# A change to a kernel

A Trainium2 kernel in raw Bass. Each change is traced through the code before it is run; then its result is given, and at the end why.

## The inputs

From the reference program:

~~~python
kernel_name = 'mk_adj_preln_d2_adj_r2_505a44'
~~~

The reference program's inputs, by name, type and shape:

~~~text
x: float32 [4096, 256]
adj: float32 [4096, 4096]
L0_gnn_weight: float32 [256, 256]
L0_gnn_bias: float32 [256]
L0_gnn_node_w: float32 [256, 1]
L0_gnn_edge_w: float32 [256, 256]
L1_gnn_W: float32 [256, 256]
~~~

## The kernel

This version passes the check below. Parts that the changes do not touch are left out, as marked.

~~~python
import math
from contextlib import ExitStack
import concourse.bass as bass
from concourse import mybir
P = 128
ALU = mybir.AluOpType
ACT = mybir.ActivationFunctionType
F32 = mybir.dt.float32
BF16 = mybir.dt.bfloat16
F16 = mybir.dt.float16
I32 = mybir.dt.int32
AX = mybir.AxisListType.X
RMAX = bass.bass_isa.ReduceOp.max
RADD = bass.bass_isa.ReduceOp.add
LN_EPS = 1e-5
EPS = 1e-10
CLIP = 1.0 - 1e-7
CLIP32 = 1.0 - 2.0 ** -23
ATCLIP = 0.5 * math.log((1.0 + CLIP32) / (1.0 - CLIP32))
NEG_BIG = -9000000000000000.0
GB = 4
SLOTS = 16
BPW = 3
TILES = 5
MAIN = 4
OCT = 8
SPILL = 2
def gnn_program(nc, x, adj, weight, bias, node_w, edge_w, W1, out):
    N, D = x.shape
    NB = N // P
    NG = NB // GB
    assert NG % 2 == 0 and NG >= 4
    KD = D // P
    DY = D + 1
    DYP = DY + 3
    CH = 512
    NCH = N // CH
    WORK = 30240
    P0_AT = 25600
    KEY = 256
    BITS = N // KEY
    UNITS = 2
    HALVES = 4
    UW = N // UNITS
    GT = GB * TILES
    EW = TILES * P
    EXP = 127 + 8
    MASK = -(1 << 23)
    TPC = CH // P
    table_h = nc.dram_tensor("table_h", [N, D], F32, kind="Internal").ap()
    table_y = nc.dram_tensor("table_y", [N, DYP], F32, kind="Internal").ap()
    rows = lambda t: t.rearrange("(b p) d -> p b d", p=P)
    x_r, out_r, th_r, ty_r = rows(x), rows(out), rows(table_h), rows(table_y)
    with ExitStack() as ctx:
        def sb(name, shape, dt=F32):
            return ctx.enter_context(nc.sbuf_tensor(name, shape, dt))
        def sem(name):
            return ctx.enter_context(nc.semaphore(name))
        bank = [ctx.enter_context(nc.psum_tensor(f"bank{i}", [P, CH], F32)) for i in range(8)]
# ... lines 60 to 65 left out
        GXW = 3 * D // 2
# ... lines 67 to 83 left out
        fs = sb("fs", [P, TILES, D])
# ... lines 85 to 100 left out
        def barrier(eng):
            n = bars.get(eng, 0) + 1
            bars[eng] = n
            eng.drain().then_inc(bar, 1)
            eng.wait_ge(bar, 5 * n)
        def staged(eng, body, begun=0, beside=None):
            for n in range(begun, NG + 3):
                stage = lambda d: (n - d, (n - d) % 2) if 0 <= n - d < NG else None
                body(stage(0), stage(1), stage(2), stage(3))
                if beside:
                    beside(n)
# ... lines 112 to 114 left out
            def __init__(self, t):
                self.var = sem(f"{t}_var")
                self.sqrt = sem(f"{t}_sqrt")
                self.rstd = sem(f"{t}_rstd")
                self.h = sem(f"{t}_h")
                self.t = sem(f"{t}_t")
                self.hT = sem(f"{t}_hT")
                self.prod = sem(f"{t}_prod")
                self.prod_used = sem(f"{t}_prod_used")
                self.all = [self.var, self.sqrt, self.rstd, self.h, self.t, self.hT, self.prod, self.prod_used]
        class Back:
            def __init__(self, t):
# ... lines 127 to 133 left out
                self.u = sem(f"{t}_u")
                self.us = sem(f"{t}_us")
                self.o = sem(f"{t}_o")
                self.out = sem(f"{t}_out")
                self.all = [*self.front.all, self.sq, self.sq1, self.gm, self.ysz, *self.ys.values(), self.tyo, self.u, self.us,
                            self.o, self.out]
        f0 = Front("f0")
        f0.x_in = [sem(f"f0_x_in{g}") for g in range(NG)]
        bf = Back("bk")
        def front_stats(d, f, src, g):
            for b in range(GB):
                d.bn_stats(stats[:, b, :], src[:, b, :])
            d.drain()
            for b in range(GB):
                d.bn_aggr(mv[:, b, :], stats[:, b, :])
            d.drain().then_inc(f.var, 1)
        def front_scale(d, f, g):
            d.wait_ge(f.sqrt, g + 1)
            d.reciprocal(rstd[:, :], std[:, :])
            d.drain()
            d.scalar_tensor_tensor(nmr[:, :], mv[:, :, 0], -1.0, rstd[:, :], ALU.mult, ALU.mult)
            d.drain().then_inc(f.rstd, 1)
        def front_std(a, f, g):
            a.wait_ge(f.var, g + 1)
            a.activation(std[:, :], mv[:, :, 1], ACT.Sqrt, bias=eps_t[:, 0:1])
            a.drain().then_inc(f.sqrt, 1)
        def front_norm(a, f, src, g, k):
            a.wait_ge(f.rstd, g + 1)
            a.wait_ge(f.t, GB * (g + 1))
            for b in range(GB):
                a.activation(hs[:, k, b, :], src[:, b, :], ACT.Relu, bias=nmr[:, b:b + 1],
                             scale=rstd[:, b:b + 1]).then_inc(f.h, 1)
        def front_transpose(t, f, g, k):
            t.wait_ge(f.hT, g + 1)
            for b in range(GB):
                t.wait_ge(f.h, GB * g + b + 1)
                for c in range(KD):
                    last = t.transpose(bank[b // 2][:, ((b % 2) * KD + c) * P:((b % 2) * KD + c + 1) * P],
                                       hs[:, k, b, c * P:(c + 1) * P], ident[:, :])
                last.then_inc(f.t, 1)
        def front_hT(d, f, g, k):
            d.wait_ge(f.prod, GB * (g + 1))
            for j in range(GB // 2):
                d.wait_ge(f.t, GB * (g + 2) + 2 * j + 2)
                d.tensor_copy(hT[:, k, 2 * j:2 * j + 2, :, :].rearrange("p b c n -> p (b c n)"), bank[j][:, :])
            d.drain().then_inc(f.hT, 1)
        def front_product(t, f, rhs, n, g, k):
            t.wait_ge(f.hT, g + 2)
            t.wait_ge(f.prod_used, g + 1)
            for b in range(GB):
                for c in range(KD):
                    last = t.matmul(bank[2 + b][:, 0:n], hT[:, k, b, c, :], rhs[:, c, 0:n],
                                    start=(c == 0), stop=(c == KD - 1))
                last.then_inc(f.prod, 1)
# ... lines 188 to 190 left out
        MEAN, VAR, STD, RSTD, NMR = (cs(k) for k in range(15, 20))
        BATCHES = ((0, 1, 2, 3), (4, 5, 6), (7,))
        span = lambda i: slice(BATCHES[i][0] * GB, BATCHES[i][-1] * GB + GB)
        def norm_stats(d, g):
            for b in range(GB):
                d.bn_stats(stats[:, b, :], x1[:, g * GB + b, :])
            d.drain()
            for b in range(GB):
                n = g * GB + b
                d.bn_aggr(col[:, 15:17, n:n + 1].rearrange("p a b -> p (a b)"), stats[:, b, :])
            d.drain()
        def norm_scale(d, f, i):
            d.wait_ge(f.sqrt, i + 1)
            d.reciprocal(RSTD[:, span(i)], STD[:, span(i)])
            d.drain()
            d.scalar_tensor_tensor(NMR[:, span(i)], MEAN[:, span(i)], -1.0, RSTD[:, span(i)], ALU.mult, ALU.mult)
            d.drain().then_inc(f.rstd, 1)
        def norm_root(a, f, i):
            a.wait_ge(f.var, i + 1)
            a.activation(STD[:, span(i)], VAR[:, span(i)], ACT.Sqrt, bias=eps_t[:, 0:1])
            a.drain().then_inc(f.sqrt, 1)
            a.wait_ge(f.rstd, i + 1)
        def norm_rows(a, f, g):
            for n in range(g * GB, g * GB + GB):
                a.activation(hsA[:, n, :], x1[:, n, :], ACT.Relu, bias=NMR[:, n:n + 1],
                             scale=RSTD[:, n:n + 1]).then_inc(f.h, 1)
        def norm_transposes(t, f, g):
            if g:
                t.wait_ge(f.hT, g)
            for b in range(GB):
                t.wait_ge(f.h, g * GB + b + 1)
                for c in range(KD):
                    last = t.transpose(bank[b // 2][:, ((b % 2) * KD + c) * P:((b % 2) * KD + c + 1) * P],
                                       hsA[:, g * GB + b, c * P:(c + 1) * P], ident[:, :])
                if b % 2:
                    last.then_inc(f.t, 1)
        def norm_columns(d, f, g):
            if g >= 2:
                d.wait_ge(f.prod, GB * (g - 1))
            for j in range(GB // 2):
                d.wait_ge(f.t, GB // 2 * g + j + 1)
                d.tensor_copy(hT[:, g % 2, 2 * j:2 * j + 2, :, :].rearrange("p b c n -> p (b c n)"), bank[j][:, :])
            d.drain().then_inc(f.hT, 1)
        def norm_squares(d, B, g):
            d.wait_ge(B.front.h, GB * (g + 1))
            for b in range(GB):
                n = g * GB + b
                d.tensor_tensor_reduce(out=fs[:, b, :], in0=hsA[:, n, :], in1=hsA[:, n, :], scale=1.0, scalar=0.0,
                                       op0=ALU.mult, op1=ALU.add, accum_out=S1[:, n:n + 1])
            d.drain().then_inc(B.sq1, 1)
# ... lines 241 to 274 left out
        A = {n: sem("ga_" + n) for n in (
            "hn", "staged", "stage_free", "setT", "setTc", "adj", "x", "done", "gT", "gTc", "scores",
            "masked", "max", "exp", "weights", "pt", "ptc", "agg", "aggc", "aggT", "aggTc", "proj")}
        def ga_sp(e):
            e.dma_start(hn, th_r).then_inc(A["hn"], 16)
            with e.Fori(0, NB) as i:
                e.wait_ge(A["done"], i + 1)
                e.dma_start(ad, adj[bass.ds(i * P, P), :]).then_inc(A["adj"], 16)
                e.dma_start(xr, x[bass.ds(i * P, P), :]).then_inc(A["x"], 16)
            e.wait_ge(A["done"], NB + 1)
# ... lines 285 to 341 left out
                def add_chunk(c):
                    t.wait_ge(A["ptc"], NCH * i + c + 1)
                    for q in range(TPC):
                        n = c * TPC + q
                        last = t.matmul(bank[5][:, 0:D], pt[:, c % 2, q * P:(q + 1) * P], hn[:, n, :],
                                        start=(n == 0), stop=(n == NB - 1))
                    return last
# ... lines 349 to 384 left out
        SPILL_AT = 24400
# ... lines 386 to 449 left out
        L = {n: sem("fa_" + n) for n in (
# ... lines 451 to 498 left out
        def load_block(e, n, k):
            if isinstance(n, int) and n < 2:
                rows_n = adj[n * P:(n + 1) * P, :]
            else:
                e.wait_ge(L["conv"], UNITS * (n - 1))
                rows_n = adj[bass.ds(n * P, P), :]
            e.dma_start(adu[:, k, :, :].rearrange("p h n -> p (h n)"), rows_n).then_inc(L["adj"][k], 16)
        EARLY = GB + 2
        def fast_load(e):
            with e.Fori(0, (NB - EARLY) // 2) as j:
                for n in range(2):
                    load_block(e, 2 * j + EARLY + n, n)
        def unit_conv(a, g, k, u):
            b, h = u // UNITS, u % UNITS
            a.wait_ge(L["adj"][b % 2], 16 * (2 * g + b // 2 + 1))
            a.wait_ge(L["pack"], UNITS * GB * g + UNITS * b + h + 1)
            a.activation(abf[:, u % HALVES, :], adu[:, b % 2, h, :], ACT.Copy,
                         accum_out=cnt[:, k, b, h:h + 1]).then_inc(L["conv"], 1)
        def early_act(a):
            def beside(n):
                if 1 <= n <= UNITS * GB:
                    unit_conv(a, 0, 0, n - 1)
                if n == NG + 2:
                    for u in range(HALVES):
                        unit_conv(a, 1, 1, u)
            return beside
# ... lines 525 to 527 left out
                def conv(u, group):
                    if group:
                        g, k = group
                        if u == 0 and not (isinstance(g, int) and g < 2):
                            a.wait_ge(L["nv"], g - 1)
                        unit_conv(a, g, k, u)
                ahead = (wd[0] + 1, 1 - wd[1]) if wd and not (isinstance(wd[0], int) and wd[0] + 1 >= NG) else None
                def ott(b):
                    if at_:
                        g, k = at_
                        if b == 0:
                            a.wait_ge(L["otp"], g + 1)
                        a.wait_ge(L["ott"], GB * g + b + 1)
                        a.activation(ot[:, b * TILES:(b + 1) * TILES, :],
                                     t6b[:, 0:EW].rearrange("p (q n) -> p q n", q=TILES),
                                     ACT.Copy).then_inc(L["otc"], 1)
                def aggregate(b):
                    if ag_:
                        g, k = ag_
                        a.wait_ge(L["agg"], GB * g + b + 2 * GB + 1)
                        a.wait_ge(L["proj"], GB * g + b + 1)
                        a.activation(aT[:, b % 2, :, :].rearrange("p c n -> p (c n)"), bank[4 + b % 2][:, 0:D],
                                     ACT.Copy).then_inc(L["aggc"], 1)
# ... lines 551 to 616 left out
        def fast_flag(p):
            p.wait_ge(L["flag1"], 1)
            p.partition_all_reduce(badc[:, 1:2], badc[:, 0:1], P, RMAX)
            p.drain()
            p.tensor_copy(flag[:, :], badc[:, 1:2])
            p.drain().then_inc(s_flag, 1)
        def general_path(eng, *parts):
            eng.wait_ge(s_flag, 1)
            f = eng.value_load(flag[0:1, 0:1], min_val=0, max_val=1)
            with eng.If(f > 0):
                for part in parts:
                    barrier(eng)
                    if part:
                        part(eng)
                eng.nop()
            with eng.Else():
                eng.nop()
        BY_DVE = GT - 10
        EB = (3, 4, 5)
        def unit_pack(t, g, u, banks):
            b, h = u // UNITS, u % UNITS
            into = bank[banks[b % 2]]
            if h == 0:
                t.wait_ge(L["key"], GB * g + b + 1)
                t.matmul(into[:, 0:KEY], idb, iokb, start=True, stop=False)
            t.wait_ge(L["conv"], UNITS * GB * g + UNITS * b + h + 1)
            for m in range(BITS // UNITS):
                mm = h * BITS // UNITS + m
                last = t.matmul(into[:, 0:KEY], wid[:, mm, :], abf[:, u % HALVES, m * KEY:(m + 1) * KEY],
                                start=False, stop=(mm == BITS - 1))
            last.then_inc(L["pack"], 1)
        def early_pe(t):
            t.wait_ge(s_const, 1)
            t.sem_inc(L["pack"], HALVES)
            def beside(n):
                if 2 <= n <= UNITS * GB + 1:
                    unit_pack(t, 0, n - 2, (6, 7))
            return beside
# ... lines 655 to 658 left out
                def pack(u):
                    if wd:
                        unit_pack(t, wd[0], u, (0, 1))
# ... lines 662 to 674 left out
                def ott(b):
                    if at_:
                        g, k = at_
                        if b == 0 and not ag_:
                            t.wait_ge(s_restfree, NG + 2)
                        if b == 0:
                            t.wait_ge(L["x1"], GB * g + GB)
                        t.wait_ge(L["otc"], GB * g + b + 1)
                        for q in range(TILES):
                            last = t.transpose(t6b[:, q * P:(q + 1) * P], am[:, k, b, q * P:(q + 1) * P], idb)
                        last.then_inc(L["ott"], 1)
# ... lines 686 to 803 left out
            def beside(n):
                if n == 6:
                    keys(d, 0, 0, 0, (6, 7))
                if n == NG + 1:
                    keys(d, 0, 0, 1, (6, 7))
                if n == NG + 2:
                    d.drain()
                    d.tensor_reduce(cs(0)[:, 0:1], logit[:, :], AX, ALU.max)
                    d.drain().then_inc(s_red, 1)
                    edge_list(d, 0, 0, None)
# ... lines 814 to 923 left out
            def by_slot(g, k):
                d.drain()
                e, r = ee[:, 0, :], ee[:, 1, :]
                then(d, d.tensor_copy(e3[:, :, 0], e))
                d.tensor_tensor(pr, bc(iok[:, 0:SLOTS], [P, GB, SLOTS], 1),
                                bc(nv[:, k, :], [P, GB, SLOTS], 2), ALU.is_ge)
                then(d, d.tensor_tensor(r, e, e3[:, :, 0], ALU.subtract))
                then(d, d.tensor_copy(e3[:, :, 1], r))
                then(d, d.tensor_tensor(e3[:, :, 2], r, e3[:, :, 1], ALU.subtract))
                d.tensor_tensor(oe, bc(oh[:, k, :, :], [P, GT, 3, SLOTS], 2),
                                bc(e3[:, :, 0:3], [P, GT, 3, SLOTS], 3), ALU.mult)
                d.drain().then_inc(L["ohe"], 1)
            def row_max(g, k):
                d.wait_ge(L["es"], g + 1)
                then(d, d.scalar_tensor_tensor(es, pr, -1e30, es_sums, ALU.mult, ALU.add))
                then(d, d.tensor_reduce(sm[:, 0, :], es, AX, ALU.max))
                d.tensor_scalar(sm[:, 1, :], sm[:, 0, :], -1.0, None, ALU.mult)
                then(d, d.tensor_copy(m3[:, :, 0], sm[:, 0, :]))
                d.drain().then_inc(L["smax"], 1)
                then(d, d.tensor_tensor(sm[:, 4, :], sm[:, 0, :], m3[:, :, 0], ALU.subtract))
                then(d, d.tensor_copy(m3[:, :, 1], sm[:, 4, :]))
                d.tensor_tensor(m3[:, :, 2], sm[:, 4, :], m3[:, :, 1], ALU.subtract)
                d.drain().then_inc(L["m3"], 1)
# ... lines 947 to 960 left out
            def new_x(g, k, b):
                d.wait_ge(L["xb"], g + 1)
                d.wait_ge(L["proj"], GB * g + b // 2 * 2 + 4)
                d.scalar_tensor_tensor(x1[:, at(g * GB + b), :],
                                       bank[7 - b // 2][:, b % 2 * D:(b % 2 + 1) * D], sm[:, 3, b:b + 1],
                                       xr2[:, k, b, :], ALU.mult, ALU.add).then_inc(L["x1"], 1)
# ... lines 967 to 1035 left out
        def ask(d):
            asked[0] += 1
            d.drain().then_inc(s_asked, 1)
            d.wait_ge(s_answered, asked[0])
        def pose(d):
            asked[0] += 1
            d.drain().then_inc(s_asked, 1)
        def hear(d):
            d.wait_ge(s_answered, asked[0])
        def answer(a, o_, i_, func, then_func=None):
            answered[0] += 1
            a.wait_ge(s_asked, answered[0])
            a.activation(o_, i_, func)
            a.drain().then_inc(s_answered, 1)
            if then_func is not None:
                a.activation(tab[:, :], eps_t[:, :], then_func)
        def then(d, ins):
            d.drain()
        def root(d, i_):
            d.tensor_scalar(i_, i_, EPS * EPS, None, ALU.max)
            ask(d)
        def artanh_first(d, i_, y, u, t):
            then(d, d.tensor_scalar(y, i_, CLIP, None, ALU.min))
            then(d, d.tensor_scalar(u, y, -1.0, 1.0, ALU.mult, ALU.add))
            then(d, d.reciprocal(t, u))
            then(d, d.scalar_tensor_tensor(y, y, 2.0, t, ALU.mult, ALU.mult))
            d.tensor_scalar(u, y, 1.0, None, ALU.add)
        def artanh_second(d, o_, y, u, t):
            then(d, d.tensor_scalar(u, u, 1.0, None, ALU.subtract))
            then(d, d.tensor_scalar(t, u, 0.0, None, ALU.is_equal))
            d.tensor_tensor(u, u, t, ALU.add)
            then(d, d.tensor_tensor(o_, o_, t, ALU.add))
            then(d, d.reciprocal(t, u))
            then(d, d.scalar_tensor_tensor(o_, o_, 0.5, t, ALU.mult, ALU.mult))
            then(d, d.tensor_tensor(o_, o_, y, ALU.mult))
# ... lines 1071 to 1084 left out
        def lengths_act(a, part):
            if part == 0:
                answer(a, XN, S1, ACT.Sqrt, ACT.Ln)
            if part == 1:
                answer(a, ATH, T2, ACT.Ln, ACT.Sqrt)
        EARLY_M, LATE_M = slice(0, 20), slice(20, NB)
# ... lines 1091 to 1112 left out
        def mobius_act(a, c, phase):
            if phase == 0:
                answer(a, MN[:, c], S2[:, c], ACT.Sqrt, ACT.Tanh)
            if phase == 1:
                answer(a, TH[:, c], Z[:, c], ACT.Tanh, ACT.Sqrt)
# ... lines 1118 to 1122 left out
        M = {n: sem("gm_" + n) for n in ("y", "adj", "adj_used", "t", "tc", "nom", "nomc", "alpha")}
        def gm_sp(e):
            e.dma_start(yr, ty_r).then_inc(M["y"], 16)
            with e.Fori(0, NB) as i:
                e.wait_ge(M["t"], NCH * (i + 1))
                e.wait_ge(M["alpha"], i + 1)
                e.dma_start(ad2, adj[bass.ds(i * P, P), :]).then_inc(M["adj"], 16)
        def gm_pe(t):
            t.sem_inc(M["t"], NCH)
            t.wait_ge(M["y"], 16)
            with t.Fori(0, NB) as i:
                t.wait_ge(M["adj"], 16 * (i + 1))
                t.wait_ge(M["nomc"], i + 1)
                def add_chunk(c):
                    t.wait_ge(M["tc"], NCH * i + c + 1)
                    for q in range(TPC):
                        n = c * TPC + q
                        last = t.matmul(bank[5][:, 0:DY], at2[:, c % 2, q * P:(q + 1) * P], yr[:, n, 0:DY],
                                        start=(n == 0), stop=(n == NB - 1))
                    return last
                for c in range(NCH):
                    for q in range(TPC):
                        n = c * TPC + q
                        last = t.transpose(bank[3 + c % 2][:, q * P:(q + 1) * P], ad2[:, n * P:(n + 1) * P],
                                           ident[:, :])
                    last.then_inc(M["t"], 1)
                    if c:
                        add_chunk(c - 1)
                add_chunk(NCH - 1).then_inc(M["nom"], 1)
        def gm_act(a):
            a.sem_inc(M["nomc"], 1)
            with a.Fori(0, NB) as i:
                for c in range(NCH):
                    a.wait_ge(M["t"], NCH * (i + 1) + c + 1)
                    a.activation(at2[:, c % 2, :], bank[3 + c % 2][:, :], ACT.Copy).then_inc(M["tc"], 1)
                a.wait_ge(M["nom"], i + 1)
                a.activation(nom[:, bass.ds(i, 1), :], bank[5][:, 0:DY], ACT.Copy)
                a.drain().then_inc(M["nomc"], 1)
        def gm_dve(d):
            d.sem_inc(M["alpha"], 1)
            with d.Fori(0, NB) as i:
                d.wait_ge(M["adj"], 16 * (i + 1))
                d.tensor_reduce(alpha[:, bass.ds(i, 1)], ad2, AX, ALU.add).then_inc(M["alpha"], 1)
            d.wait_ge(M["nomc"], NB + 1)
            with d.Fori(0, NB) as i:
                squares(d, i)
                d.drain()
        def squares(d, n):
            v = nom[:, at(n), 0:D]
            d.scalar_tensor_tensor(fs[:, 0, :], v, 0.0, v, ALU.max, ALU.mult, accum_out=SP[:, at(n)])
            d.scalar_tensor_tensor(fs[:, 1, :], v, 0.0, v, ALU.min, ALU.mult, accum_out=SN[:, at(n)])
        assert nom_end <= WORK
        MW, SW = MAIN * P, SPILL * P
        CW = MW + SW
        gtm, o = arena(nom_end, OCT * MAIN, DYP)
        gtm = gtm.rearrange("p (k q) d -> p k q d", k=OCT)
        gts, o = arena(o, 2 * SPILL, DYP)
        gts = gts.rearrange("p (k q) d -> p k q d", k=2)
        otf, o = arena(o, 2 * (MAIN + SPILL), P)
        otf = otf.rearrange("p (k q) n -> p k q n", k=2)
        iow2, o = arena(o, MW, dt=F16)
        idb2, o = arena(o, P, dt=BF16)
        mm2, o = arena(o, 2, CW, dt=BF16)
        mm1, o = arena(o, CW, dt=BF16)
        assert o <= SPILL_AT, o
        nva, o = arena(SPILL_AT, NB)
        total, o = arena(o, NB)
        over, o = arena(o, NB)
        shift, o = arena(o, NB)
        place, o = arena(o, NB)
        spill_first, o = arena(o, NB)
        spill_last, o = arena(o, NB)
        part, o = arena(o, 2, NB)
        parts, o = arena(o, NB, 2, dt=BF16)
        found, o = arena(o, OCT)
        spill_idx, o = arena(o, OCT)
        move, o = arena(o, NB, SW, dt=BF16)
        assert o <= WORK, o
        spill_ix = spill_idx.bitcast(I32)
        F = {n: sem("fm_" + n) for n in (
            "const",
            "m",
            "t",
            "tc",
            "nom",
            "nomc",
            "u",
            "us",
            "o",
            "o_pool",
            "out")}
        F["main"] = [sem(f"fm_main{k}") for k in range(OCT)]
        F["spill"] = [sem(f"fm_spill{k}") for k in range(2)]
        X = {n: sem("sx_" + n) for n in ("counts", "total", "places", "move_dve", "move_pool", "found", "idx")}
        def spill_counts(d):
            d.tensor_tensor(nva, last_e[:, :], first_e[:, :], ALU.subtract)
            d.drain().then_inc(X["counts"], 1)
        def spill_totals(p):
            p.wait_ge(X["counts"], 1)
            p.partition_all_reduce(total, nva, P, RADD)
            p.drain().then_inc(X["total"], 1)
        def spill_places(d):
            by_oct = lambda v: v.rearrange("p (o b) -> p o b", b=OCT)
            d.wait_ge(X["total"], 1)
            d.memset(shift, 0.0)
            then(d, d.tensor_scalar(over, total, float(MW), 0.0, ALU.subtract, ALU.max))
            for b in range(1, OCT):
                then(d, d.tensor_tensor(by_oct(shift)[:, :, b], by_oct(shift)[:, :, b - 1],
                                        by_oct(over)[:, :, b - 1], ALU.add))
            d.tensor_tensor(place, shift, over, ALU.add)
            d.tensor_scalar(spill_first, first_e[:, :], float(MW), float(MW), ALU.max, ALU.subtract)
            d.tensor_scalar(spill_last, last_e[:, :], float(MW), float(MW), ALU.max, ALU.subtract)
            d.drain()
            then(d, d.scalar_tensor_tensor(bad[:, :], place, float(SW), bad[:, :], ALU.is_gt, ALU.max))
            d.tensor_tensor(spill_first, spill_first, shift, ALU.add)
            d.tensor_tensor(spill_last, spill_last, shift, ALU.add)
            d.tensor_reduce(badc[:, 0:1], bad[:, :], AX, ALU.max)
            d.tensor_scalar(place, shift, posc[:, 0:1], 1.0, ALU.add, ALU.add)
            d.tensor_scalar(over, over, posc[:, 0:1], None, ALU.is_gt)
            d.drain().then_inc(L["flag1"], 1)
            then(d, d.tensor_tensor(place, place, over, ALU.mult))
            d.tensor_scalar(place, place, 1.0, None, ALU.subtract)
            fifth = idx[:, :].rearrange("p (n q) -> p n q", q=TILES)[:, :, TILES - 1]
            d.tensor_scalar(part[:, 0, :].bitcast(I32), fifth, 8, None, ALU.logical_shift_right)
            d.tensor_scalar(part[:, 1, :].bitcast(I32), fifth, KEY - 1, None, ALU.bitwise_and)
            d.drain().then_inc(X["places"], 1)
            for v in range(2):
                d.tensor_copy(parts[:, :, v], part[:, v, :].bitcast(I32))
        def spill_moves(v, blocks):
            for n in blocks:
                v.tensor_scalar(move[:, n, :], iow[:, 0:SW], place[:, n:n + 1], None, ALU.is_equal)
        def spill_pe(t):
            t.wait_ge(X["move_dve"], 1)
            t.wait_ge(X["move_pool"], 1)
            for o in range(NB // OCT):
                for q in range(SPILL):
                    for b in range(OCT):
                        n = o * OCT + b
                        last = t.matmul(bank[7][:, (o * SPILL + q) * 2:(o * SPILL + q) * 2 + 2],
                                        move[:, n, q * P:(q + 1) * P], parts[:, n, :],
                                        start=(b == 0), stop=(b == OCT - 1))
            last.then_inc(X["found"], 1)
        def spill_indices(d):
            got = bank[7][:, 0:2 * OCT].rearrange("p (n v) -> p n v", v=2)
            d.wait_ge(X["found"], 1)
            then(d, d.tensor_copy(found, got[:, :, 1]))
            then(d, d.scalar_tensor_tensor(found, got[:, :, 0], float(KEY), found, ALU.mult, ALU.add))
            d.tensor_copy(spill_ix, found)
            d.drain().then_inc(X["idx"], 1)
        def fm_pool(p):
            p.iota(iow2, pattern=[[1, MW]], base=0, channel_multiplier=0, allow_small_or_imprecise_dtypes=True)
            p.tensor_copy(idb2, ident[:, :])
            p.drain().then_inc(F["const"], 1)
            p.wait_ge(bf.tyo, 16 * NG)
            p.wait_ge(X["idx"], 1)
            for n in range(NB):
                o = n // OCT
                if n % OCT == 0:
                    if o >= 2:
                        p.wait_ge(F["nom"], OCT * o)
                        p.sem_inc(s_go, 1)
                    for q in range(SPILL):
                        m = o * SPILL + q
                        p.indirect_dma_start(gts[:, o % 2, q, :], None, table_y,
                                             bass.IndirectOffsetOnAxis(spill_ix[:, m:m + 1], 0)) \
                            .then_inc(F["spill"][o % 2], 16)
                p.wait_ge(F["nom"], n + 1)
                p.sem_inc(s_go, 1)
                for q in range(MAIN):
                    p.indirect_dma_start(gtm[:, n % OCT, q, :], None, table_y,
                                         bass.IndirectOffsetOnAxis(idx[:, n * TILES + q:n * TILES + q + 1], 0)) \
                        .then_inc(F["main"][n % OCT], 16)
        FIRST, THEN, LAST = slice(0, 20), slice(20, 28), slice(28, NB)
        AT_FIRST, AT_THEN, AT_OUT = 21, 29, 25
        def fm_dve(d):
            d.sem_inc(F["m"], 2)
            d.wait_ge(F["const"], 1)
            def mask(n):
                d.wait_ge(F["t"], n + 1)
                d.tensor_scalar(mm1[:, 0:MW], iow2, last_e[:, n:n + 1], None, ALU.is_lt)
                then(d, d.tensor_scalar(mm1[:, MW:CW], iow2[:, 0:SW], spill_last[:, n:n + 1], None, ALU.is_lt))
                d.scalar_tensor_tensor(mm2[:, n % 2, 0:MW], iow2, first_e[:, n:n + 1], mm1[:, 0:MW], ALU.is_ge, ALU.mult)
                d.scalar_tensor_tensor(mm2[:, n % 2, MW:CW], iow2[:, 0:SW], spill_first[:, n:n + 1], mm1[:, MW:CW],
                                       ALU.is_ge, ALU.mult)
                d.drain().then_inc(F["m"], 1)
            def measured(n):
                d.wait_ge(F["nomc"], n + 3)
                squares(d, n)
            for n in range(NB):
                mask(n)
                if n >= 2:
                    measured(n - 2)
                if 0 <= n - AT_FIRST < 4:
                    midpoint_dve(d, FIRST, n - AT_FIRST)
                if n - AT_FIRST == 3:
                    d.drain().then_inc(F["u"], 1)
                if 0 <= n - AT_OUT < 5:
                    for b in range(GB):
                        add_x(d, GB * (n - AT_OUT) + b, F["us"], F["o"])
                if 0 <= n - AT_THEN < 3:
                    midpoint_dve(d, THEN, n - AT_THEN)
            measured(NB - 2)
            midpoint_dve(d, THEN, 3)
            d.drain().then_inc(F["u"], 1)
            measured(NB - 1)
            for phase in range(4):
                midpoint_dve(d, LAST, phase)
            d.drain().then_inc(F["u"], 1)
            for n in range(LAST.start, NB):
                add_x(d, n, F["us"], F["o"])
        def add_x(d, n, ready, done):
            d.wait_ge(ready, n + 1)
            d.tensor_tensor(x1[:, n, :], nom[:, n, 0:D], x1[:, n, :], ALU.add).then_inc(done, 1)
        def scaled_relu(a, n, done):
            a.activation(nom[:, n, 0:D], nom[:, n, 0:D], ACT.Relu, scale=F3[:, n:n + 1]).then_inc(done, 1)
        def fm_out_pool(p):
            for n in range(THEN.start, THEN.stop):
                add_x(p, n, F["us"], F["o_pool"])
        def fm_out_sp(e):
            for g in range(NG):
                if GB * g < FIRST.stop:
                    e.wait_ge(F["o"], GB * (g + 1))
                elif GB * g < THEN.stop:
                    e.wait_ge(F["o_pool"], GB * (g + 1) - THEN.start)
                else:
                    e.wait_ge(F["o"], GB * (g + 1) - (THEN.stop - THEN.start))
                e.dma_start(out_r[:, grp(g), :], x1[:, grp(g), :]).then_inc(F["out"], 16)
            e.wait_ge(F["out"], 16 * NG)
        def fm_pe(t):
            t.sem_inc(F["t"], 2)
            t.sem_inc(F["nom"], 2 * GB)
            t.wait_ge(F["const"], 1)
            for n in range(NB):
                o = n // OCT
                t.wait_ge(F["m"], n + 3)
                t.wait_ge(F["tc"], n + 1)
                tb = bank[6 + n % 2][:, :].bitcast(BF16)
                for q in range(MAIN + SPILL):
                    last = t.transpose(tb[:, q * P:(q + 1) * P], mm2[:, n % 2, q * P:(q + 1) * P], idb2)
                last.then_inc(F["t"], 1)
                t.wait_ge(F["tc"], n + 3)
                t.wait_ge(F["nomc"], n + 1)
                if n % OCT == 0:
                    t.wait_ge(F["spill"][o % 2], 16 * SPILL * (o // 2 + 1))
                for q in range(SPILL):
                    t.matmul(bank[4 + n % 2][:, 0:DY], otf[:, n % 2, MAIN + q, :], gts[:, o % 2, q, 0:DY],
                             start=(q == 0), stop=False)
                t.wait_ge(F["main"][n % OCT], 16 * MAIN * (o + 1))
                for q in range(MAIN):
                    last = t.matmul(bank[4 + n % 2][:, 0:DY], otf[:, n % 2, q, :], gtm[:, n % OCT, q, 0:DY],
                                    start=False, stop=(q == MAIN - 1))
                last.then_inc(F["nom"], 1)
        def fm_act(a):
            a.sem_inc(F["tc"], 2)
            a.sem_inc(F["nomc"], 2)
            a.activation(tab[:, :], eps_t[:, :], ACT.Sqrt)
            for n in range(NB):
                a.wait_ge(F["t"], n + 3)
                a.wait_ge(F["nom"], n + 2 * GB - 1)
                a.activation(otf[:, n % 2, :, :],
                             bank[6 + n % 2][:, :].bitcast(BF16)[:, 0:CW].rearrange("p (q n) -> p q n", q=MAIN + SPILL),
                             ACT.Copy).then_inc(F["tc"], 1)
                if 0 <= n + 1 - AT_FIRST < 3:
                    midpoint_act(a, FIRST, n + 1 - AT_FIRST)
                if 0 <= n + 1 - AT_OUT < 5:
                    a.wait_ge(F["u"], 1)
                    for b in range(GB):
                        scaled_relu(a, GB * (n + 1 - AT_OUT) + b, F["us"])
                if 0 <= n + 1 - AT_THEN < 3:
                    midpoint_act(a, THEN, n + 1 - AT_THEN)
                if n == NB - 1:
                    a.wait_ge(F["u"], 2)
                    for b in range(GB):
                        scaled_relu(a, THEN.start + b, F["us"])
                a.wait_ge(F["nom"], n + 2 * GB + 1)
                a.activation(nom[:, n, :], bank[4 + n % 2][:, 0:DY], ACT.Copy)
                a.drain().then_inc(F["nomc"], 1)
            for b in range(GB):
                scaled_relu(a, THEN.start + GB + b, F["us"])
            for phase in range(3):
                midpoint_act(a, LAST, phase)
            a.wait_ge(F["u"], 3)
            for n in range(LAST.start, NB):
                scaled_relu(a, n, F["us"])
        SP, SN, F3 = cs(16), cs(17), cs(8)
        ALL = slice(0, NB)
        def midpoint_dve(d, c, phase):
            S0, DN, RD, WW, NN, TA, FF, S5, F3, U1, U2, U3 = (col[:, k, c] for k in range(12))
            S14, S4, SP, SN = (col[:, k, c] for k in range(14, 18))
            R14, R4, RP, RN = (col[:, k, c] for k in range(19, 23))
            den = nom[:, c, D]
            if phase == 0:
                d.drain()
                then(d, d.tensor_scalar(U1, den, 0.0, None, ALU.is_ge))
                d.tensor_tensor(S0, SP, SN, ALU.add)
                then(d, d.tensor_scalar(U1, U1, 2.0, -1.0, ALU.mult, ALU.add))
                then(d, d.tensor_tensor(DN, den, U1, ALU.mult))
                then(d, d.scalar_tensor_tensor(DN, DN, EPS, U1, ALU.max, ALU.mult))
                then(d, d.reciprocal(RD, DN))
                then(d, d.tensor_tensor(S4, S0, RD, ALU.mult))
                then(d, d.tensor_tensor(S4, S4, RD, ALU.mult))
                then(d, d.tensor_scalar(S14, S4, -1.0, 1.0, ALU.mult, ALU.add))
                d.tensor_scalar(S14, S14, EPS, None, ALU.max)
                pose(d)
            if phase == 1:
                hear(d)
                then(d, d.tensor_scalar(U2, R14, 1.0, None, ALU.add))
                then(d, d.reciprocal(WW, U2))
                then(d, d.tensor_tensor(NN, R4, WW, ALU.mult))
                then(d, d.tensor_scalar(NN, NN, EPS, None, ALU.max))
                artanh_first(d, NN, U1, U2, U3)
                pose(d)
            if phase == 2:
                hear(d)
                artanh_second(d, TA, U1, U2, U3)
                d.reciprocal(U1, NN)
                then(d, d.tensor_tensor(TA, TA, alpha[:, c], ALU.mult))
                d.tensor_tensor(U1, U1, WW, ALU.mult)
                then(d, d.tensor_scalar(TA, TA, ATCLIP, -ATCLIP, ALU.min, ALU.max))
                then(d, d.tensor_tensor(U1, U1, RD, ALU.mult))
                then(d, d.tensor_tensor(FF, TA, U1, ALU.mult))
                d.tensor_tensor(U1, FF, RP, ALU.mult)
                then(d, d.tensor_tensor(U2, FF, RN, ALU.mult))
                then(d, d.scalar_tensor_tensor(S5, U2, -1.0, U1, ALU.mult, ALU.max))
                then(d, d.tensor_scalar(NN, S5, EPS, None, ALU.max))
                d.reciprocal(U1, NN)
                pose(d)
                then(d, d.tensor_tensor(U1, U1, FF, ALU.mult))
            if phase == 3:
                hear(d)
                then(d, d.tensor_tensor(F3, TA, U1, ALU.mult))
        def midpoint_act(a, c, phase):
            S14, R14, NN, TA, U2 = slice(14, 18), slice(19, 23), 4, 5, 10
            if phase == 0:
                answer(a, col[:, R14, c], col[:, S14, c], ACT.Sqrt, ACT.Ln)
            if phase == 1:
                answer(a, col[:, TA, c], col[:, U2, c], ACT.Ln, ACT.Tanh)
            if phase == 2:
                answer(a, col[:, TA, c], col[:, NN, c], ACT.Tanh, ACT.Sqrt)
        SCALED_BY = {"dve": (0, 2, 4, 5, 7), "pool": (1, 3), "act": (6,)}
        def table_sp(e, B):
            for g in range(NG):
                by = [name for name in SCALED_BY if g in SCALED_BY[name]][0]
                e.wait_ge(B.ys[by], SCALED_BY[by].index(g) + 1)
                e.dma_start(ty_r[:, grp(g), :], ys[:, g, :, :]).then_inc(B.tyo, 16)
        def scale_rows(v, B, by, g):
            for b in range(GB):
                n = g * GB + b
                v.tensor_scalar(ys[:, g, b, 0:D], mx[:, n, :], GR[:, n:n + 1], None, ALU.mult)
            v.tensor_copy(ys[:, g, :, D], GM1[:, g * GB:g * GB + GB])
            v.drain().then_inc(B.ys[by], 1)
        def out_sp(e, B):
            for g in range(NG):
                e.wait_ge(B.o, GB * (g + 1))
                e.dma_start(out_r[:, grp(g), :], x1[:, grp(g), :]).then_inc(B.out, 16)
            e.wait_ge(B.out, 16 * NG)
        def table_pool(p, B):
            p.memset(ys[:, :, :, D:DYP], 0.0)
            p.drain().then_inc(B.ysz, 1)
            p.wait_ge(B.gm, 1)
            for g in SCALED_BY["pool"]:
                scale_rows(p, B, "pool", g)
        def second_early_act(a, B):
            for i in (0, 1):
                norm_root(a, B.front, i)
                for g in BATCHES[i]:
                    norm_rows(a, B.front, g)
        def second_act(a, B):
            f = B.front
            for g in range(NG):
                a.wait_ge(B.sq1, g + 1)
                for b in range(GB):
                    n = g * GB + b
                    a.wait_ge(f.prod, n + 1)
                    a.activation(mx[:, n, :], bank[2 + b][:, 0:D], ACT.Copy)
                    a.activation(hs[:, g % 2, b, :], bank[2 + b][:, 0:D], ACT.Square, accum_out=S2[:, n:n + 1])
                    if g == 5 and b == 1:
                        mobius_act(a, EARLY_M, 0)
                a.drain().then_inc(f.prod_used, 1)
                if g == 0:
                    norm_root(a, f, 2)
                    norm_rows(a, f, NG - 1)
                if g in (2, 3):
                    lengths_act(a, g - 2)
                if g == 5:
                    mobius_act(a, EARLY_M, 1)
            a.drain().then_inc(B.sq, 1)
            for phase in range(2):
                mobius_act(a, LATE_M, phase)
            a.wait_ge(B.gm, 2)
            a.wait_ge(B.ysz, 1)
            for g in SCALED_BY["act"]:
                for b in range(GB):
                    n = g * GB + b
                    a.activation(ys[:, g, b, 0:D], mx[:, n, :], ACT.Copy, scale=GR[:, n:n + 1])
                a.activation(ys[:, g, :, D], GM1[:, g * GB:g * GB + GB], ACT.Copy)
                a.drain().then_inc(B.ys["act"], 1)
        def out_act(a, B):
            for phase in range(3):
                midpoint_act(a, ALL, phase)
            a.wait_ge(B.u, 1)
            for n in range(NB):
                scaled_relu(a, n, B.us)
        def second_pe(t, B):
            f = B.front
            def product(g):
                t.wait_ge(f.hT, g + 1)
                if g:
                    t.wait_ge(f.prod_used, g)
                for b in range(GB):
                    for c in range(KD):
                        last = t.matmul(bank[2 + b][:, 0:D], hT[:, g % 2, b, c, :], w1[:, c, :],
                                        start=(c == 0), stop=(c == KD - 1))
                    last.then_inc(f.prod, 1)
            for g in range(NG):
                if g + 1 < NG:
                    norm_transposes(t, f, g + 1)
                product(g)
        def second_early_dve(d, B):
            for i in (0, 1):
                for g in BATCHES[i]:
                    norm_stats(d, g)
                d.drain().then_inc(B.front.var, 1)
                norm_scale(d, B.front, i)
            for g in range(6):
                norm_squares(d, B, g)
            norm_columns(d, B.front, 0)
        def second_dve(d, B, sparse):
            f = B.front
            norm_stats(d, NG - 1)
            d.drain().then_inc(f.var, 1)
            if sparse:
                spill_counts(d)
            norm_columns(d, f, 1)
            norm_squares(d, B, 6)
            norm_columns(d, f, 2)
            norm_scale(d, f, 2)
            if sparse:
                spill_places(d)
            norm_columns(d, f, 3)
            norm_squares(d, B, NG - 1)
            lengths_dve(d, 0)
            norm_columns(d, f, 4)
            lengths_dve(d, 1)
            if sparse:
                spill_moves(d, range(0, 8))
            norm_columns(d, f, 5)
            lengths_dve(d, 2)
            if sparse:
                spill_moves(d, range(8, 16))
                d.drain().then_inc(X["move_dve"], 1)
            norm_columns(d, f, 6)
            d.wait_ge(f.prod_used, 5)
            mobius_dve(d, EARLY_M, 0)
            mobius_dve(d, EARLY_M, 1)
            norm_columns(d, f, 7)
            mobius_dve(d, EARLY_M, 2)
            d.drain().then_inc(B.gm, 1)
            d.wait_ge(B.ysz, 1)
            for g in (0, 2, 4):
                scale_rows(d, B, "dve", g)
            d.wait_ge(B.sq, 1)
            for phase in range(3):
                mobius_dve(d, LATE_M, phase)
            d.drain().then_inc(B.gm, 1)
            for g in (5, 7):
                scale_rows(d, B, "dve", g)
            if sparse:
                spill_indices(d)
        def out_dve(d, B):
            for phase in range(4):
                midpoint_dve(d, ALL, phase)
            d.drain().then_inc(B.u, 1)
            for n in range(NB):
                add_x(d, n, B.us, B.o)
        def front_pe(f, rhs, n):
            def steps(t):
                def body(st, nm, tr, pd):
                    if tr:
                        front_transpose(t, f, *tr)
                    if pd:
                        front_product(t, f, rhs, n, *pd)
                return body
            return steps
# ... lines 1607 to 1609 left out
            def load(g):
                e.dma_start(x1[:, grp(g), :], x_r[:, grp(g), :]).then_inc(f0.x_in[g], 16)
# ... lines 1612 to 1625 left out
            def store(g, k):
                e.wait_ge(f0.h, GB * (g + 1))
                e.dma_start(th_r[:, grp(g), :], hs[:, k, :, :]).then_inc(s_th[k], 16)
# ... lines 1629 to 1635 left out
            def table(e):
                table_sp(e, bf)
                e.wait_ge(bf.tyo, 16 * NG)
            def back_again(e):
                for used in bf.all:
                    e.sem_clear(used)
                ga_sp(e)
# ... lines 1643 to 1652 left out
            def split(g, k):
                for b in (2, 3):
                    p.wait_ge(s_rest, GB * g + b + 1)
                    p.tensor_copy(gx_b[:, at(g * GB + b), D:2 * D], res[:, k, b, :])
                p.drain()
                for b in (2, 3, 0, 1):
                    if b == 0:
                        p.wait_ge(s_mid, g + 1)
                    blk = at(g * GB + b)
                    p.tensor_tensor(gx_b[:, blk, 2 * D:3 * D], res[:, k, b, :], gx_b[:, blk, D:2 * D],
                                    ALU.subtract)
                p.drain().then_inc(s_restfree, 1)
# ... lines 1665 to 1691 left out
                def hi(b):
                    if pd:
                        g, k = pd
                        a.wait_ge(f0.prod, GB * (g + 2) + b + 1)
                        a.activation(gx_b[:, at(g * GB + b), 0:D], bank[2 + b][:, 0:D], ACT.Copy).then_inc(s_hi, 1)
# ... lines 1697 to 1751 left out
                def rest(b):
                    if pd:
                        g, k = pd
                        if b == 0:
                            d.wait_ge(s_restfree, g + 1)
                        d.wait_ge(s_hi, GB * g + b + 1)
                        d.tensor_tensor(res[:, k, b, :], bank[2 + b][:, 0:D], gx_b[:, at(g * GB + b), 0:D],
                                        ALU.subtract).then_inc(s_rest, 1)
                        d.tensor_copy(logit[:, at(g * GB + b)], bank[2 + b][:, D:DY])
# ... lines 1761 to 1787 left out
_INS = ['x', 'adj', 'L0_gnn_weight', 'L0_gnn_bias', 'L0_gnn_node_w', 'L0_gnn_edge_w', 'L1_gnn_W']
def kernel(**inputs):
# ... lines 1790 to 1794 left out
    for name in _INS:
        a = np.ascontiguousarray(inputs[name])
        arrays[f"in_{name}"] = a
        args.append(nc.dram_tensor(f"in_{name}", a.shape, mybir.dt.from_np(a.dtype), kind="ExternalInput").ap())
    out = nc.dram_tensor("out_0", inputs['x'].shape, F32, kind="ExternalOutput").ap()
# ... lines 1800 to 1802 left out
~~~

## The check

Each version is built for the chip and then run in the instruction-level simulator with its race detector on. The run must end, and the outputs must be finite and agree with the reference within bounds. A version can fail by a data race, a semaphore race, a deadlock, NaN or inf, wrong values, a read of memory that it has not written, or a refusal by the build. The simulator fills memory that was never written with NaN and refuses most reads of bytes that still belong to an earlier tile.

## Change 1, to the kernel above

~~~diff
--- before.py
+++ after.py
@@ -1322,9 +1322,10 @@
                 if 0 <= n - AT_THEN < 3:
                     midpoint_dve(d, THEN, n - AT_THEN)
             measured(NB - 2)
+            d.drain()
+            measured(NB - 1)
             midpoint_dve(d, THEN, 3)
             d.drain().then_inc(F["u"], 1)
-            measured(NB - 1)
             for phase in range(4):
                 midpoint_dve(d, LAST, phase)
             d.drain().then_inc(F["u"], 1)
@@ -1352,14 +1353,18 @@
             t.sem_inc(F["t"], 2)
             t.sem_inc(F["nom"], 2 * GB)
             t.wait_ge(F["const"], 1)
-            for n in range(NB):
-                o = n // OCT
+            def turn(n):
                 t.wait_ge(F["m"], n + 3)
                 t.wait_ge(F["tc"], n + 1)
                 tb = bank[6 + n % 2][:, :].bitcast(BF16)
                 for q in range(MAIN + SPILL):
                     last = t.transpose(tb[:, q * P:(q + 1) * P], mm2[:, n % 2, q * P:(q + 1) * P], idb2)
                 last.then_inc(F["t"], 1)
+            turn(0)
+            for n in range(NB):
+                o = n // OCT
+                if n + 1 < NB:
+                    turn(n + 1)
                 t.wait_ge(F["tc"], n + 3)
                 t.wait_ge(F["nomc"], n + 1)
                 if n % OCT == 0:
@@ -1376,29 +1381,31 @@
             a.sem_inc(F["tc"], 2)
             a.sem_inc(F["nomc"], 2)
             a.activation(tab[:, :], eps_t[:, :], ACT.Sqrt)
-            for n in range(NB):
+            def turned(n):
                 a.wait_ge(F["t"], n + 3)
                 a.wait_ge(F["nom"], n + 2 * GB - 1)
                 a.activation(otf[:, n % 2, :, :],
                              bank[6 + n % 2][:, :].bitcast(BF16)[:, 0:CW].rearrange("p (q n) -> p q n", q=MAIN + SPILL),
                              ACT.Copy).then_inc(F["tc"], 1)
+            turned(0)
+            for n in range(NB):
+                if n + 1 < NB:
+                    turned(n + 1)
                 if 0 <= n + 1 - AT_FIRST < 3:
                     midpoint_act(a, FIRST, n + 1 - AT_FIRST)
                 if 0 <= n + 1 - AT_OUT < 5:
                     a.wait_ge(F["u"], 1)
                     for b in range(GB):
                         scaled_relu(a, GB * (n + 1 - AT_OUT) + b, F["us"])
-                if 0 <= n + 1 - AT_THEN < 3:
+                if 0 <= n + 1 - AT_THEN < 2:
                     midpoint_act(a, THEN, n + 1 - AT_THEN)
-                if n == NB - 1:
-                    a.wait_ge(F["u"], 2)
-                    for b in range(GB):
-                        scaled_relu(a, THEN.start + b, F["us"])
                 a.wait_ge(F["nom"], n + 2 * GB + 1)
                 a.activation(nom[:, n, :], bank[4 + n % 2][:, 0:DY], ACT.Copy)
                 a.drain().then_inc(F["nomc"], 1)
-            for b in range(GB):
-                scaled_relu(a, THEN.start + GB + b, F["us"])
+            midpoint_act(a, THEN, 2)
+            a.wait_ge(F["u"], 2)
+            for n in range(THEN.start, THEN.stop):
+                scaled_relu(a, n, F["us"])
             for phase in range(3):
                 midpoint_act(a, LAST, phase)
             a.wait_ge(F["u"], 3)
~~~

### Trace

1. The diff, hunk by hunk.
- fm_dve tail: `measured(NB - 1)` moves ahead of `midpoint_dve(d, THEN, 3)`, with a `d.drain()` before it. It touches fs, SP, SN, nom and F["nomc"].
- fm_pe: the transposes become `turn(n)`; `turn(0)` runs first and `turn(n + 1)` precedes product n. Banks 6/7, mm2, F["m"], F["tc"], F["t"].
- fm_act: the copy to otf becomes `turned(n)`, also one block ahead. Banks 6/7, otf, F["t"], F["nom"], F["tc"].
- fm_act: the THEN midpoint keeps phases 0 and 1 in the loop; phase 2 and the scaled_relu of blocks 20..23 move after it, where those of blocks 24..27 already stood. F["u"], F["us"], s_asked, s_answered.

2. Constants. hT copies fill a 512-column bank from 2 blocks × KD × 128, so KD = 2 and D = 256. FIRST = 0..19, THEN = 20..27 and LAST = 28..NB-1, with GB = 4; NG has eight groups in SCALED_BY, so NB = 32. Starting credits: m = 2, t = 2, nom = 8, tc = 2, nomc = 2.

3. First trips on PE.
- `turn(0)` needs m ≥ 3 and tc ≥ 1. `turn(1)` needs m ≥ 4 (mask 1) and tc ≥ 2, held by credit.
- mask(1) needs t ≥ 2, also credit. The DVE reaches measured only at n = 2, so mask(1) waits on no product.
- Product 0 needs tc ≥ 3 (turned(0)), nomc ≥ 1, and the gathers. ACT's turned(0) needs t ≥ 3 and nom ≥ 7; turned(1) needs t ≥ 4 and nom ≥ 8, the credit. Neither needs product 0, so the start moves.

4. Does turn(n+1) overwrite a bank that ACT still reads? It writes bank 6 + (n+1)%2, last filled by turn(n-1). `t.wait_ge(F["tc"], n + 1)` called with n+1 asks tc ≥ n+2, which is n copies, turned(0..n-1). The reader has finished. ACT may then read the other bank for turned(n); different banks do not collide.

5. Does turned(n+1) overwrite otf under the PE? It writes half (n+1)%2, last read by product n-1. Its wait is nom ≥ n+8; after product n-1, nom = 8+n. Exact. For n = 30: turned(31) asks nom ≥ 38, products 0..29 done, and product 29 used half 1. Product 30 may be running on half 0. The wait `F["tc"], n + 3` before product n is turned(n) itself.

6. Does mask overwrite mm2 too early? mask(n) asks t ≥ n+1, meaning turn(n-2) is done, the last reader of that half. Still right, because t is counted by transposes, not by PE loop position. Product banks 4/5: product n asks nomc ≥ n+1, evacuations 0..n-2, and its bank was used by n-2. Closed.

7. Bank 7 before the loop. `spill_pe` leaves its results in bank 7, and `spill_indices` reads them on the DVE. Formerly turn(1) came behind product 0, hence behind the spill gather, which follows X["idx"]. Now turn(1) goes ahead of that gather. Could it overwrite bank 7 before the read? turn(1) needs m ≥ 4, so mask(0) and mask(1) have completed on the DVE. The printed second_dve ends in spill_indices; mx and GM work there feeds fm. The call order of second_dve and fm_dve is in left-out lines, but the gather chain (Pool waits X["idx"], measured(0) needs product 0) could not finish with fm_dve first. Closed.

8. otf half 1 is also written earlier in time. Its arena bytes' former tenants are allocated in lines left out. Engine work is ordered through mask(1) and F["const"]; what a former DMA tenant might be is not shown, so nothing is concluded from it.

9. Middle trips, n = 20..29, for a cycle. ACT trip 20 does turned(21), then FIRST phase 0. The DVE poses it in trip 21, after mask(21) and measured(19) (nomc ≥ 22, evacuation 19, ACT trip 19). Fine. DVE trip 22 needs evacuation 20, which ACT issues after answering. DVE trip 24 raises u to 1; ACT waits u ≥ 1 in trip 24 after turned(25), whose mask(25) comes later than that increment. DVE trip 25's add_x waits us from ACT trip 24, whose turned(25) needs of the DVE nothing later than mask(25), ahead of add_x. No cycle. At ACT trip 28, the last four FIRST relus precede THEN phase 0, and DVE trip 29 does add_x before the pose: same order.

10. The end. DVE trip 31 hears phase 1 (ACT trip 29) and poses phase 2. It then runs measured(30), nomc ≥ 33, and measured(31), nomc ≥ 34. ACT trips 30 and 31 evacuate blocks 30 and 31 without answering or waiting on u. Product 31 needs only turned(31) and gathers. So both waits are met; ACT leaves the loop, answers phase 2, and the DVE's `hear` in phase 3 passes. u becomes 2, the relus 20..27 run, and LAST phases alternate in unchanged order. No second pose comes between, so asked and answered counts agree.

11. Same-engine hazards. measured(30) and measured(31) both write fs[:, 0, :] and fs[:, 1, :]. The Trainium skill's Vector page warns that back-to-back DVE order is no guard for same-engine reads of fresh data, and the added `d.drain()` separates these writes. THEN phase 3 reads U1, drained at the end of phase 2, and TA behind s_answered. LAST phase 0 reads SP/SN 28..31 after two drains; den was published by nomc. On ACT each nom evacuation is drained before any relu.

12. Counts downstream. us runs 1..32 in block order: 20, then 8, then 4. Pool's add_x of 20..27 waits n+1, and the relus of those blocks come after u = 2, so F3 is written. measured(20..27) finished before u = 2. F["o"] totals are unchanged.

13. Weighing. Every shifted wait matches its count, and no cycle appears. The riskiest new access is turn(1) writing bank 7 ahead of product 0; `t.wait_ge(F["m"], n + 3)` closes it through DVE order after spill_indices. The small remaining doubt is the arena's earlier tenants. The forecast is a pass.

Verdict before the run: it passes the check (chance of passing: 88 in 100).

### Result

The version passed the check. It also gave the right result on a Trainium2 chip.

## Why change 1 passed

A near version failed with a data race:

~~~text
RaceCondition: Single-core race (core 0)
WRITE(fs) without proper synchronization with prior op WRITE(fs) which is DVE instruction #1802, but this WRITE is only synchronized with DVE instructions through #1801.
Prior Instruction I-10408 : DVE TensorScalarPtr wait:S[fm_nomc]>=33 out=[dt.float32@fs_set:[[1280, 128], [1, 256]], dt.float32@col_set+542:[[768, 128], [1, 1]]] in=[dt.float32@work_set+7710:[[30240, 128], [1, 256]], 0, dt.float32@work_set+7710:[[30240, 128], [1, 256]]] op0=AluOpType.max reverse0=False op1=AluOpType.mult reverse1=False apply_transpose=False is_tensor_scalar_addr=False is_scalar_tensor_tensor=True is_tensor_tensor_scan=False negate_second_output=False 
[cut]
~~~

From that version to this one:

~~~diff
--- before.py
+++ after.py
@@ -1323,4 +1323,5 @@
                     midpoint_dve(d, THEN, n - AT_THEN)
             measured(NB - 2)
+            d.drain()
             measured(NB - 1)
             midpoint_dve(d, THEN, 3)
~~~

The change puts `measured(NB - 2)` and `measured(NB - 1)` next to each other on the DVE, and both calls of `squares` write the same scratch, `fs[:, 0, :]` and `fs[:, 1, :]`. The added `d.drain()` between them keeps this right.

The near version lacks only that line. Its message names a second WRITE(fs) ordered only through DVE instruction #1801 against a prior WRITE(fs), #1802. The prior waits `S[fm_nomc]>=33`, which is n + 3 for n = 30. It uses op0 max and accumulates at col_set+542 = 16 × 32 + 30, so it is the first instruction of `squares(d, 30)`. The later write is cut from the message; it is likely the first of `squares(d, 31)`.

The deciding rule is the checker's, seen in the message: two DVE writes of the same bytes need something between them that orders the second behind the completion of the first, such as a drain, and queue order is not enough. Nor is just any wait enough: the near version still has the wait of `measured(NB - 1)` on `F["nomc"]`, but ACT raises that count for its own copy, without having waited for anything the DVE issued from the earlier write on, so it says nothing of the earlier DVE write. Before the change, `midpoint_dve(d, THEN, 3)` with its one drain, and the drain that raises `F["u"]`, stood between these calls. In the loop, the drains in `mask(n)` separate successive calls.

The look-ahead waits also fit: `turn(n + 1)` asks tc ≥ n + 2, so copies 0..n-1 are done, and `turned(n + 1)` asks nom ≥ n + 8, so products 0..n-1 are done. Whether the near version gives wrong data on a chip was not run.

The trace in hindsight. The forecast was right. Step 11 decided it: it found the two writes of fs and the added drain between them. Steps 3 to 6 recount correctly. So does step 10, except that "Product 31 needs only turned(31) and gathers" leaves out its wait nomc ≥ 32; that is evacuation 29, made in ACT trip 29, so the conclusion stands. Step 11's "LAST phase 0 reads SP/SN 28..31 after two drains" is false: from the last `squares`, the drains before S0 is formed are one in THEN phase 3, the one carrying F["u"], the opening one of phase 0 and the one after U1, four in all. Step 8 rested on the left-out arena lines, and step 7 partly on a call order not printed; the result settles both doubts for the check, and the correct chip run agrees. Step 13 ranked bank 7 above fs, the place where the near version actually failed.

To carry over. When a reordering makes two calls on one DVE queue adjacent and both write the same scratch tile, list the instructions that used to stand between them and check that a drain, or a wait that proves the earlier call finished, is still there.
